# Query/key product rebuilt from split-precision F32R operands, with its own patch staging buffer, split steps on two engines and new semaphores

A Trainium2 kernel in raw Bass, reviewed for correctness before it was run.

## The reference

~~~python
import numpy as np
import jax
import jax.numpy as jnp
def _softmax(x, axis=-1):
    return jax.nn.softmax(x, axis=axis)
def _gelu(x):
    return jax.nn.gelu(x, approximate=True)
def _silu(x):
    return jax.nn.silu(x)
def _sigmoid(x):
    return jax.nn.sigmoid(x)
def _layernorm(x, axis=-1, eps=1e-05):
    m = jnp.mean(x, axis=axis, keepdims=True)
    v = jnp.var(x, axis=axis, keepdims=True)
    return (x - m) / jnp.sqrt(v + eps)
def _scatter_add(tgt, idx, src, axis=0):
    return tgt.at[idx].add(src)
def _segment_sum(src, seg, n):
    return jax.ops.segment_sum(src, seg, n)
kernel_name = 'mk_vit_tower_postln_d1_tok_img256_r4_6442ec'
def setup_inputs(seed: int=0):
    np.random.seed(seed)
    _w = jnp.asarray
    def _rec_inputs():
        import jax
        import jax.numpy as jnp
        _rk = jax.random.key(seed)
        x = -0.000395706 + 0.999959 * jax.random.normal(jax.random.fold_in(_rk, 1), (32, 1, 224, 224), jnp.float32)
        return x
    x = _rec_inputs()
    def _L0_tok_setup():
        import jax, jax.numpy as jnp
        import numpy as np
        IMAGE_SIZE = 224
        PATCH_SIZE = 7
        EMBED_DIM = 64
        NUM_PATCHES = (IMAGE_SIZE // PATCH_SIZE) ** 2
        PATCH_DIM = PATCH_SIZE ** 2
        key = jax.random.key(seed)
        kx, kw, kb, kp = jax.random.split(key, 4)
        x = jax.random.normal(kx, (64, 1, IMAGE_SIZE, IMAGE_SIZE), dtype=jnp.float32)
        bound = 1.0 / np.sqrt(PATCH_DIM)
        W = jax.random.uniform(kw, (EMBED_DIM, PATCH_DIM), minval=-bound, maxval=bound, dtype=jnp.float32)
        b = jax.random.uniform(kb, (EMBED_DIM,), minval=-bound, maxval=bound, dtype=jnp.float32)
        pos = jax.random.uniform(kp, (1, NUM_PATCHES, EMBED_DIM), dtype=jnp.float32)
        return {'x': x, 'W': W, 'b': b, 'pos': pos}
    _L0_tok_all = _L0_tok_setup()
    _L0_tok_in = {k: v for k, v in _L0_tok_all.items() if k in ('W', 'b', 'pos')}
    del _L0_tok_all
    def _L0_attn_setup():
        import jax, jax.numpy as jnp
        import numpy as np
        import math
        B, S, D = (4, 1024, 64)
        key = jax.random.key(seed)
        ks = jax.random.split(key, 9)
        s = 1.0 / math.sqrt(D)
        return {'src': jax.random.normal(ks[0], (B, S, D), dtype=jnp.float32), 'Wq': jax.random.normal(ks[1], (D, D), dtype=jnp.float32) * s, 'bq': jax.random.normal(ks[2], (D,), dtype=jnp.float32) * s, 'Wk': jax.random.normal(ks[3], (D, D), dtype=jnp.float32) * s, 'bk': jax.random.normal(ks[4], (D,), dtype=jnp.float32) * s, 'Wv': jax.random.normal(ks[5], (D, D), dtype=jnp.float32) * s, 'bv': jax.random.normal(ks[6], (D,), dtype=jnp.float32) * s, 'Wo': jax.random.normal(ks[7], (D, D), dtype=jnp.float32) * s, 'bo': jax.random.normal(ks[8], (D,), dtype=jnp.float32) * s}
    _L0_attn_all = _L0_attn_setup()
    _L0_attn_in = {k: v for k, v in _L0_attn_all.items() if k in ('Wq', 'bq', 'Wk', 'bk', 'Wv', 'bv', 'Wo', 'bo')}
    del _L0_attn_all
    def _L0_ffn_setup():
        import math
        import jax, jax.numpy as jnp
        import numpy as np
        CAPACITY_FACTOR = 1.25
        key = jax.random.key(seed)
        ks = jax.random.split(key, 5)
        B, L, D, F, E = (8, 2048, 64, 256, 8)
        h = jax.random.normal(ks[0], (B, L, D), dtype=jnp.float32)
        gate_w = jax.random.normal(ks[1], (D, E), dtype=jnp.float32) * 0.02
        gate_b = jnp.zeros((E,), dtype=jnp.float32)
        w1 = jax.random.normal(ks[2], (E, D, F), dtype=jnp.float32) * (1.0 / math.sqrt(D))
        b1 = jnp.zeros((E, F), dtype=jnp.float32)
        w2 = jax.random.normal(ks[3], (E, F, D), dtype=jnp.float32) * (1.0 / math.sqrt(F))
        b2 = jnp.zeros((E, D), dtype=jnp.float32)
        return {'h': h, 'gate_w': gate_w, 'gate_b': gate_b, 'w1': w1, 'b1': b1, 'w2': w2, 'b2': b2}
    _L0_ffn_all = _L0_ffn_setup()
    _L0_ffn_in = {k: v for k, v in _L0_ffn_all.items() if k in ('gate_w', 'gate_b', 'w1', 'b1', 'w2', 'b2')}
    del _L0_ffn_all
    return {'x': x, 'L0_tok_W': _L0_tok_in['W'], 'L0_tok_b': _L0_tok_in['b'], 'L0_tok_pos': _L0_tok_in['pos'], 'L0_attn_Wq': _L0_attn_in['Wq'], 'L0_attn_bq': _L0_attn_in['bq'], 'L0_attn_Wk': _L0_attn_in['Wk'], 'L0_attn_bk': _L0_attn_in['bk'], 'L0_attn_Wv': _L0_attn_in['Wv'], 'L0_attn_bv': _L0_attn_in['bv'], 'L0_attn_Wo': _L0_attn_in['Wo'], 'L0_attn_bo': _L0_attn_in['bo'], 'L0_ffn_gate_w': _L0_ffn_in['gate_w'], 'L0_ffn_gate_b': _L0_ffn_in['gate_b'], 'L0_ffn_w1': _L0_ffn_in['w1'], 'L0_ffn_b1': _L0_ffn_in['b1'], 'L0_ffn_w2': _L0_ffn_in['w2'], 'L0_ffn_b2': _L0_ffn_in['b2']}
def reference(x, L0_tok_W, L0_tok_b, L0_tok_pos, L0_attn_Wq, L0_attn_bq, L0_attn_Wk, L0_attn_bk, L0_attn_Wv, L0_attn_bv, L0_attn_Wo, L0_attn_bo, L0_ffn_gate_w, L0_ffn_gate_b, L0_ffn_w1, L0_ffn_b1, L0_ffn_w2, L0_ffn_b2):
    import jax
    import jax.numpy as jnp
    def _L0_tok_ref(x, W, b, pos):
        import jax, jax.numpy as jnp
        import numpy as np
        IMAGE_SIZE = 224
        PATCH_SIZE = 7
        EMBED_DIM = 64
        NUM_PATCHES = (IMAGE_SIZE // PATCH_SIZE) ** 2
        PATCH_DIM = PATCH_SIZE ** 2
        B = x.shape[0]
        p = PATCH_SIZE
        n = IMAGE_SIZE // p
        patches = x.reshape(B, n, p, n, p).transpose(0, 1, 3, 2, 4).reshape(B, n * n, p * p)
        out = jnp.einsum('bnd,ed->bne', patches, W) + b + pos
        return out
    def _L0_attn_ref(src, Wq, bq, Wk, bk, Wv, bv, Wo, bo):
        import jax, jax.numpy as jnp
        import numpy as np
        import math
        B, S, D = (4, 1024, 64)
        q = src @ Wq.T + bq
        k = src @ Wk.T + bk
        v = src @ Wv.T + bv
        row_mask = (q[:, :, 0] != 0) & (k[:, :, 0] != 0)
        mask = row_mask[:, :, None]
        scale = 1.0 / math.sqrt(D)
        scores = jnp.einsum('bid,bjd->bij', q, k) * scale
        scores = jnp.where(mask, scores, jnp.float32(-1000000000.0))
        prob = jax.nn.softmax(scores, axis=-1)
        prob = jnp.where(mask, prob, 0.0)
        out = jnp.einsum('bij,bjd->bid', prob, v)
        return out @ Wo.T + bo
    def _L0_ffn_ref(h, gate_w, gate_b, w1, b1, w2, b2):
        import math
        import jax, jax.numpy as jnp
        import numpy as np
        CAPACITY_FACTOR = 1.25
        B, L, D = h.shape
        E = gate_w.shape[1]
        T = B * L
        C = max(1, math.ceil(CAPACITY_FACTOR * T / E))
        x = h.reshape(T, D)
        logits = x @ gate_w + gate_b
        probs = jax.nn.softmax(logits, axis=-1)
        idx = jnp.argmax(probs, axis=-1)
        prb = jnp.take_along_axis(probs, idx[:, None], axis=1)[:, 0]
        one_hot = jax.nn.one_hot(idx, E, dtype=jnp.float32)
        pos = (jnp.cumsum(one_hot, axis=0) * one_hot).sum(-1).astype(jnp.int32) - 1
        kept = pos < C
        pos_safe = jnp.where(kept, pos, C)
        buf = jnp.zeros((E, C, D), dtype=h.dtype).at[idx, pos_safe].set(x, mode='drop')
        hmid = jax.nn.relu(jnp.einsum('ecd,edf->ecf', buf, w1) + b1[:, None, :])
        ybuf = jnp.einsum('ecf,efd->ecd', hmid, w2) + b2[:, None, :]
        pos_g = jnp.minimum(pos, C - 1)
        y_tok = ybuf[idx, pos_g] * (prb * kept)[:, None]
        y = y_tok.reshape(B, L, D)
        y = jnp.nan_to_num(y, nan=0.0, posinf=10000.0, neginf=-10000.0)
        return y
    h = _L0_tok_ref(x, L0_tok_W, L0_tok_b, L0_tok_pos)
    h = _layernorm(h + _L0_attn_ref(h, L0_attn_Wq, L0_attn_bq, L0_attn_Wk, L0_attn_bk, L0_attn_Wv, L0_attn_bv, L0_attn_Wo, L0_attn_bo), axis=-1)
    h = _layernorm(h + _L0_ffn_ref(h, L0_ffn_gate_w, L0_ffn_gate_b, L0_ffn_w1, L0_ffn_b1, L0_ffn_w2, L0_ffn_b2), axis=-1)
    return h
_drawn_inputs = setup_inputs
def setup_inputs(seed=0):
    import zlib
    import numpy as np
    out = dict(_drawn_inputs(seed))
    spreads = {'L0_ffn_gate_b': (0.0, 0.1), 'L0_ffn_b1': (0.0, 0.8), 'L0_ffn_b2': (0.0, 0.8)}
    factors = {'L0_attn_bq': 4.446, 'L0_attn_bk': 8.0}
    for name, (base, spread) in spreads.items():
        noise = np.random.default_rng([zlib.crc32(name.encode()), seed]).standard_normal(out[name].shape)
        drawn = base * np.exp(spread * noise) if base else spread * noise
        out[name] = jnp.asarray(drawn.astype(out[name].dtype))
    for name, factor in factors.items():
        out[name] = (out[name] * factor).astype(out[name].dtype)
    return out
~~~

## The kernel before

This version passed the check below.

Parts that the change does not touch are left out, as marked.

~~~python
from contextlib import ExitStack
import numpy as np
import concourse.bass as bass
from concourse import mybir
F32 = mybir.dt.float32
F32R = mybir.dt.float32r
BF16 = mybir.dt.bfloat16
U32 = mybir.dt.uint32
ALU = mybir.AluOpType
ACT = mybir.ActivationFunctionType
AX = mybir.AxisListType
NB = 32
S = 1024
D = 64
PATCH = 49
P = 128
NT = S // P
T = NB * S
E = 8
FF = 256
CAP = -(-5 * T // (4 * E))
SLOTS = E * CAP
EPS = 1e-5
FAR = float(1 << 20)
FMAX = 3.4028235e38
ROW = D + 2
KTOK = D + 1 + PATCH
KA = D + 1
CG = D + E
GH = CG + 2
GP = D - 1 + GH
GT = CG + 1
HALF = 512
CH = 1024
NCH = CAP // CH
NIN = 5
HB = FF // P
WIDE = (P, P, 1, E, E, NT, E)
DEEP = (KTOK, D, D, D, E, 1, KA)
AI = 20
NINIT = SLOTS // P // AI
def build(nc, x, posT, wqk, wide, deep, w1, w2, b2, out):
    slots = nc.dram_tensor("slots", (SLOTS, ROW), F32, kind="Internal").ap()
    with ExitStack() as ctx:
        def sb(name, shape, dt=F32):
            return ctx.enter_context(nc.sbuf_tensor(name, shape, dt))
        def ps(name, shape):
            return ctx.enter_context(nc.psum_tensor(name, shape, F32))
        def sem(name):
            return ctx.enter_context(nc.semaphore(name))
        def views(tile, widths):
            at, parts = 0, []
            for w in widths:
                parts.append(tile[:, at:at + w])
                at += w
            return parts
        c_wide = sb("c_wide", [P, sum(WIDE)])
        c_deep = sb("c_deep", [D, sum(DEEP)])
        c_id, c_strict, c_sum, c_desc, c_slot0, c_tok, c_gb = views(c_wide, WIDE)
        w_t, c_centre, w_v, w_oT, w_g, w_bv, w_bl = views(c_deep, DEEP)
        c_half = sb("c_half", [P, NT])
        c_neg = sb("c_neg", [E, E])
        id16 = sb("id16", [P, P], BF16)
        strict16 = sb("strict16", [P, P], BF16)
        ones16 = sb("ones16", [P, P], BF16)
        w_e = sb("w_e", [KA, KTOK])
        w_qk = sb("w_qk", [KA, 2 * D])
        w_oTp = sb("w_oTp", [D, D])
        w_cg = sb("w_cg", [D, CG])
        w_lj = sb("w_lj", [D, P])
        w_all = sb("w_all", [KA, GP])
        w_qkx = sb("w_qkx", [KTOK, 2 * D])
        w_px = sb("w_px", [KTOK, GP])
        w_j = sb("w_j", [P, GT])
        init = sb("init", [P, AI, ROW])
        xt = sb("xt", [P, 2, S])
        hi = [sb(f"hi{i}", [P, S], F32R) for i in range(2)]
        lo = [sb(f"lo{i}", [P, S], F32R) for i in range(2)]
        mQ = [sb(f"mQ{i}", [P, S], F32R) for i in range(2)]
        sK = [sb(f"sK{i}", [P, S], F32R) for i in range(2)]
        mR = [sb(f"mR{i}", [P, S], F32R) for i in range(2)]
        sR = [sb(f"sR{i}", [P, S], F32R) for i in range(2)]
        mx = sb("mx", [P, 2, NT])
        pT = [sb(f"pT{i}", [P, S]) for i in range(4)]
        vv = sb("vv", [P, 2, NT, D])
        hh = sb("hh", [P, 2, NT, GH])
        uu = sb("uu", [P, S])
        rs = sb("rs", [P, NT])
        kz = sb("kz", [P, NT])
        mk = sb("mk", [P, NT])
        rm = sb("rm", [P, NT])
        tt = sb("tt", [P, NT, CG])
        uc = sb("uc", [P, NT, CG])
        sq = sb("sq", [P, NT, D])
        vs = sb("vs", [P, NT])
        ve = sb("ve", [P, 2, NT])
        vr = sb("vr", [P, NT])
# ... lines 98 to 117 left out
        o0 = sb("o0", [P, 2, NT, D])
        b_w1 = sb("b_w1", [KA, 2, FF])
        b_w2 = sb("b_w2", [P, 2, HB, D])
        b_b2 = sb("b_b2", [P, 2, D])
# ... lines 122 to 138 left out
        b_ix = sb("b_ix", [P, NIN, NT], U32)
        p_misc = ps("p_misc", [P, 2, HALF])
        p_sm = ps("p_sm", [P, 2, HALF])
        p_st = ps("p_st", [P, 2, HALF])
        p_u = ps("p_u", [P, 2, HALF])
        def flat(t):
            return t[:, :, :].rearrange("p a b -> p (a b)")
# ... lines 146 to 149 left out
        def per_token(ap, n):
            return ap.unsqueeze(2).broadcast_to([P, NT, n])
        def per_column(ap, n):
            return ap.unsqueeze(1).broadcast_to([P, NT, n])
        slots_c = slots.rearrange("(c p j) w -> c p j w", p=P, j=NT)
        slots_i = slots.rearrange("(k p a) w -> k p (a w)", p=P, a=AI)
        out_rows = out.rearrange("b s d -> (b s) d")
        p_y = [p_misc[:, i, :].rearrange("p (j d) -> p j d", d=D) for i in range(2)]
        turned = tiles(p_misc, GT)
        p_pos = p_sm[:, 1, 0:NT * E].rearrange("p (j e) -> p j e", e=E)
        w_loaded = sem("w_loaded")
        x_loaded = [sem(f"x_loaded{i}") for i in range(2)]
        spread = [sem(f"spread{i}") for i in range(2)]
        init_stored = sem("init_stored")
        o0_stored = [sem(f"o0_stored{i}") for i in range(2)]
        scattered = [sem(f"scattered{i}") for i in range(2)]
        const_set = sem("const_set")
        pool_set = sem("pool_set")
        setup_v = sem("setup_v")
        setup_p = sem("setup_p")
        qk_done = sem("qk_done")
        hi_ready = sem("hi_ready")
        lo_ready = sem("lo_ready")
        v_done = sem("v_done")
        v_ready = sem("v_ready")
        sm_done = sem("sm_done")
        max_done = sem("max_done")
        mt_done = sem("mt_done")
        shift_ready = sem("shift_ready")
        st_done = sem("st_done")
        exp_done = sem("exp_done")
        pv_done = sem("pv_done")
        u_ready = sem("u_ready")
        turn_done = sem("turn_done")
        tail_v = sem("tail_v")
        t_ready = sem("t_ready")
        tail_g = sem("tail_g")
        uc_ready = sem("uc_ready")
        sq_ready = sem("sq_ready")
        vs_ready = sem("vs_ready")
        rstd_ready = sem("rstd_ready")
# ... lines 191 to 214 left out
        POOL_SET = 2
        GS = 13
        NW = 5
        def of_parity(n, p, per):
            return (per // 2) * n + per - (per // 2) * p
        def run_windows(eng, step):
# ... lines 221 to 229 left out
        def max_place(n, j):
            return p_st if isinstance(n, int) and n == 0 and j % 2 else p_sm
        def after(eng, s, value):
            if not isinstance(value, int) or value > 0:
                eng.wait_ge(s, value)
        def wait_apart(eng, s, value):
            if not isinstance(value, int):
                value = eng.lower_val(value)
                eng.wait_ge(w_loaded, 16 * NW)
            if not isinstance(value, int) or value > 0:
                eng.wait_ge(s, value)
        def run_pairs(eng, step):
            step(0, True, False)
            with eng.Fori(1, E // 2 - 1) as i:
                step(i, False, False)
            step(E // 2 - 1, False, True)
        def chunk_in(i, m):
            return 16 * (2 * NCH // NIN) * i + 16 * (m // NIN) + 16
        block = ctx.enter_context(nc.Block())
        @block.sync
        def _(sp):
            for dst, src in ((c_deep[:, :], deep), (w_qk[:, :], wqk), (c_wide[:, :], wide),
                             (xt[0:D, 0, :], posT), (xt[0:D, 1, :], posT)):
                sp.dma_start(dst, src).then_inc(w_loaded, 16)
            for p in range(2):
                sp.dma_start(xt[KA:KTOK, p, :], x[p, :, :]).then_inc(x_loaded[p], 16)
            def store_default(n, p):
                sp.wait_ge(o0_ready, n + 1)
                sp.dma_start(out[n, :, :].rearrange("(p j) d -> p j d", j=NT), o0[:, p, :, :])\
                    .then_inc(o0_stored[p], 16)
            def load_patches(n, p):
                sp.wait_ge(v_done, 2 * n - 2)
                sp.dma_start(xt[KA:KTOK, p, :], x[n, :, :]).then_inc(x_loaded[p], 16)
            def step(b, par, has):
                if has(3) and has(0):
                    load_patches(b + 3, 1 - par)
                if has(2):
                    sp.wait_ge(hi_ready, b + 3)
                    sp.wait_ge(lo_ready, b + 3)
                    if has(0):
                        sp.wait_ge(st_done, NT * b + NT)
                    for dst, src in ((mQ[par][0:D, :], hi[par][0:D, :]), (mQ[par][D:P, :], hi[par][0:D, :]),
                                     (sK[par][0:D, :], hi[par][D:P, :]), (sK[par][D:P, :], lo[par][D:P, :]),
                                     (mR[par][0:D, :], lo[par][0:D, :]), (sR[par][0:D, :], hi[par][D:P, :])):
                        sp.dma_start(dst.bitcast(F32), src.bitcast(F32)).then_inc(spread[par], 16)
                if has(3) and has(1) and not has(0):
                    load_patches(b + 3, 1 - par)
                if has(-1) and has(0):
                    store_default(b - 1, 1 - par)
            run_windows(sp, step)
            def load_expert(e, q):
                sp.dma_start(b_w1[:, q, :], w1[e, :, :]).then_inc(e_loaded[q], 16)
                sp.dma_start(b_w2[:, q, :, :], w2[e, :, :, :]).then_inc(e_loaded[q], 16)
                sp.dma_start(b_b2[:, q, :], b2[e, :, :]).then_inc(e_loaded[q], 16)
            def load_chunk(c, r):
                sp.dma_start(b_in[:, r, :, :], slots_c[c, :, :, :]).then_inc(c_loaded[r], 16)
            load_expert(0, 0)
            load_expert(1, 1)
            for p in range(2):
                sp.wait_ge(scattered[p], 16 * NT * NB // 2)
            for c in range(NIN):
                load_chunk(c, c)
            store_default(NB - 1, (NB - 1) % 2)
            def pair(i, first, last):
                for m in range(2 * NCH):
                    if not (last and m + NIN >= 2 * NCH):
                        sp.wait_ge(b_o_ready, 2 * NCH * i + m + 1)
                        load_chunk(2 * NCH * i + m + NIN, m % NIN)
                    if not last and m % NCH == NCH - 1:
                        load_expert(2 * i + 2 + m // NCH, m // NCH)
            run_pairs(sp, pair)
            for p in range(2):
                sp.wait_ge(o0_stored[p], 16 * NB // 2)
            for r in range(NIN):
                sp.wait_ge(b_scattered[r], 16 * NT * E * NCH // NIN)
        @block.tensor
        def _(pe):
            pe.wait_ge(w_loaded, 16 * NW)
            pe.wait_ge(setup_v, 1)
            pe.matmul(p_misc[0:D, 0, 0:D], w_v[:, :], w_oTp[:, :], start=True, stop=True)
            pe.matmul(p_misc[0:D, 1, 0:E], c_centre[:, :], w_g[:, :], start=True, stop=True)
            pe.matmul(p_sm[0:D, 0, 0:1], w_oTp[:, :], w_bv[:, :], start=True, stop=True)\
                .then_inc(setup_p, 1)
            pe.wait_ge(setup_v, 2)
            pe.matmul(p_st[0:KA, 0, 0:CG], w_bl[:, :], w_cg[:, :], start=True, stop=True)
            pe.matmul(p_st[:, 1, 0:CG], w_lj[:, :], w_cg[:, :], start=True, stop=True)\
                .then_inc(setup_p, 1)
            pe.matmul(p_u[0:KTOK, 0, 0:2 * D], w_e[:, :], w_qk[:, :], start=True, stop=True)
            pe.wait_ge(setup_v, 3)
            pe.matmul(p_u[0:KTOK, 1, 0:GP], w_e[:, :], w_all[:, :], start=True, stop=True)\
                .then_inc(setup_p, 1)
            pe.wait_ge(setup_v, 4)
            def qk_product(n, p):
                pe.wait_ge(x_loaded[p], of_parity(n, p, 16))
                if isinstance(n, int) and n == 1:
                    pe.wait_ge(lo_ready, 1)
                after(pe, v_ready, 2 * n - 2)
                for a in range(2):
                    last = pe.matmul(p_misc[:, a, :], w_qkx[:, :],
                                     xt[0:KTOK, p, a * HALF:(a + 1) * HALF], start=True, stop=True)
                last.then_inc(qk_done, 1)
            def project(n, p, r, qk_next):
                if r == 0:
                    if qk_next:
                        pe.wait_ge(lo_ready, n + 2)
                    after(pe, t_ready, n - 1)
                else:
                    pe.wait_ge(v_ready, 2 * n + 1)
                for j in range(4):
                    t = 4 * r + j
                    last = pe.matmul(p_misc[:, j // 2, (j % 2) * GP:(j % 2 + 1) * GP],
                                     xt[0:KTOK, p, t * P:(t + 1) * P], w_px[:, :], start=True, stop=True)
                last.then_inc(v_done, 1)
            def max_scores(n, p, j):
                if j == 0:
                    pe.wait_ge(spread[p], of_parity(n, p, 96))
                    after(pe, shift_ready, n)
                    after(pe, pos_read, n - 2)
                after(pe, max_done, j - 1 if isinstance(n, int) and n == 0 else NT * n + j)
                for a in range(2):
                    last = pe.matmul(max_place(n, j)[:, a, :], mQ[p][:, j * P:(j + 1) * P],
                                     sK[p][:, a * HALF:(a + 1) * HALF], start=True, stop=True)
                last.then_inc(sm_done, 1)
            def max_turn(n, p):
                wait_apart(pe, max_done, NT * n + NT)
                pe.transpose(p_sm[0:NT, 0, 0:P], mx[:, p, :], c_id[:, :]).then_inc(mt_done, 1)
            def scores(n, p, k):
# ... lines 357 to 359 left out
                for a in range(2):
                    pe.matmul(p_st[:, a, :], sK[p][:, k * P:(k + 1) * P],
                              mQ[p][:, a * HALF:(a + 1) * HALF], start=True, stop=False)
                for a in range(2):
                    last = pe.matmul(p_st[:, a, :], sR[p][0:D + NT, k * P:(k + 1) * P],
                                     mR[p][0:D + NT, a * HALF:(a + 1) * HALF], start=False, stop=True)
                last.then_inc(st_done, 1)
            def weighted_sum(n, p, r, halves=(0, 1)):
                if r == 0:
# ... lines 369 to 371 left out
                for a in halves:
                    for k in (2 * r, 2 * r + 1):
                        c = D * (k % 2)
                        last = pe.matmul(p_u[c:c + D, a, :], vv[:, p, k, :],
                                         pT[k % 4][:, a * HALF:(a + 1) * HALF],
                                         start=(r == 0), stop=(r == 3))
                if 1 in halves:
                    last.then_inc(pv_done, 1)
            def turn_sums(n, qk_next):
                pe.wait_ge(u_ready, n + 1)
# ... lines 382 to 385 left out
                for j in range(NT):
                    last = pe.matmul(p_misc[:, j // 4, (j % 4) * GT:(j % 4 + 1) * GT],
                                     uu[:, j * P:(j + 1) * P], w_j[:, :], start=True, stop=True)
                last.then_inc(turn_done, 1)
            def positions(n):
                pe.wait_ge(oh_ready, n + 1)
                after(pe, tail_g, GS * n)
                pe.wait_ge(max_done, NT * min(n + 3, NB) if isinstance(n, int) else NT * n + 3 * NT)
                pe.matmul(p_pos, ones16[:, :], per_column(acc[:, :], E), start=True, stop=False)
                for j in range(NT):
                    pe.matmul(p_pos[:, j:NT, :], id16[:, :],
                              oh[:, j, :].unsqueeze(1).broadcast_to([P, NT - j, E]),
                              start=False, stop=False, skip_group_check=j > 0)
                pe.matmul(p_pos, strict16[:, :], per_column(ohs[:, :], E), start=False, stop=True)\
                    .then_inc(pos_done, 1)
            def step(b, par, has):
# ... lines 402 to 408 left out
                for k in range(NT):
                    if has(0):
                        scores(b, par, k)
                    if has(-1):
                        if k == 0:
                            weighted_sum(b - 1, q, 3)
                        if k == 1:
                            turn_sums(b - 1, has(2))
                    if k == 2 and has(0):
                        weighted_sum(b, par, 0, (0,))
                    if has(1):
# ... lines 420 to 430 left out
            def rows_turn(i, m):
# ... lines 432 to 434 left out
                for j in range(NT):
                    last = pe.transpose(p_st[0:D, j // 4, (j % 4) * P:(j % 4 + 1) * P],
                                        b_in[:, r, j, 0:D], c_id[:, :])
                last.then_inc(b_t_done, 1)
            def hidden(c, q):
                pe.wait_ge(b_xT_ready, c + 1)
                for f in range(HB):
                    after(pe, b_relu, HB * c - HB + f + 1)
                    for a in range(2):
                        last = pe.matmul((p_sm, p_u)[f][:, a, :], b_w1[:, q, f * P:(f + 1) * P],
                                         b_xT[0:KA, a * HALF:(a + 1) * HALF], start=True, stop=True)
                    last.then_inc(b_h_done, 1)
            def pair(i, first, last):
                for m in range(2 * NCH):
                    c, q = 2 * NCH * i + m, m // NCH
                    if m % NCH == 0:
                        pe.wait_ge(e_loaded[q], 48 * (i + 1))
                    hidden(c, q)
                    if not (last and m == 2 * NCH - 1):
                        rows_turn(i, m + 1)
                    pe.wait_ge(b_relu, HB * c + HB)
                    after(pe, b_y_read, c - 1)
                    for j in range(NT):
                        for f in range(HB):
                            mm = pe.matmul(p_y[m % 2][:, j, :], b_h[:, f, j * P:(j + 1) * P],
                                           b_w2[:, q, f, :], start=(f == 0), stop=(f == HB - 1))
                    mm.then_inc(b_y_done, 1)
            def keep_warm(n):
                for a in range(n):
                    pe.matmul(p_u[:, a % 2, :], c_id[:, :], pT[0][:, 0:HALF], start=True, stop=True)
            pe.wait_ge(tail_g, GS * NB)
            keep_warm(12)
            rows_turn(0, 0)
            keep_warm(1)
            run_pairs(pe, pair)
        @block.scalar
        def _(act):
            act.wait_ge(setup_v, 4)
            def qk_high(n, p):
                act.wait_ge(qk_done, n + 1)
                if not isinstance(n, int) or n >= 2:
                    act.wait_ge(spread[p], of_parity(n - 2, p, 96))
                act.activation(hi[p][:, :], flat(p_misc), ACT.Copy).then_inc(hi_ready, 1)
            def v_copy(n, p, r):
                act.wait_ge(v_done, 2 * n + r + 1)
                if r == 0:
                    after(act, pv_done, 4 * n - 4)
                    after(act, uc_ready, n - 1)
                pv = p_misc[:, :, 0:2 * GP].rearrange("p a (t c) -> p a t c", c=GP)
                t = slice(4 * r, 4 * r + 4)
                act.activation(vv[:, p, t, 0:D - 1].rearrange("p (a t) c -> p a t c", a=2),
                               pv[:, :, :, 0:D - 1], ACT.Copy)
                act.activation(hh[:, p, t, :].rearrange("p (a t) c -> p a t c", a=2),
                               pv[:, :, :, D - 1:GP], ACT.Copy).then_inc(v_ready, 1)
            def exponent(n, k):
                act.wait_ge(st_done, NT * n + k + 1)
                after(act, pv_done, 4 * n + k // 2 - 1)
                act.activation(pT[k % 4][:, :], flat(p_st), ACT.Exp).then_inc(exp_done, 1)
            def u_copy(n):
                act.wait_ge(pv_done, 4 * n + 4)
                after(act, turn_done, n)
                act.activation(uu[:, :], flat(p_u), ACT.Copy).then_inc(u_ready, 1)
            def square(n):
                act.wait_ge(uc_ready, n + 1)
                after(act, vs_ready, n)
                act.activation(sq[:, :, :], uc[:, :, 0:D], ACT.Square).then_inc(sq_ready, 1)
            def gate_exp(n):
                act.wait_ge(gap_ready, n + 1)
                after(act, prob_ready, n)
                act.activation(ex[:, :, :], ld[:, :, :], ACT.Exp).then_inc(ex_ready, 1)
            def step(b, par, has):
                q = 1 - par
                if has(2):
                    qk_high(b + 2, par)
                for k in range(NT):
                    if k == 1 and has(-1):
                        u_copy(b - 1)
                    if has(0):
                        exponent(b, k)
                    if k == 3 and has(-1):
                        square(b - 1)
                    if k == 7 and has(-1):
                        gate_exp(b - 1)
                    if k in (3, 6) and has(1):
                        v_copy(b + 1, q, k // 6)
            run_windows(act, step)
            def xT_copy(c):
                act.wait_ge(b_t_done, c + 1)
                after(act, b_h_done, HB * c)
                act.activation(b_xT[0:D, :], flat(p_st)[0:D, :], ACT.Copy).then_inc(b_xT_ready, 1)
            def squares(c):
                act.wait_ge(b_c_ready, c + 1)
                act.activation(b_sq[:, :, :], b_c[:, :, :], ACT.Square).then_inc(b_sq_ready, 1)
            def deviation(c):
                act.wait_ge(b_vs_ready, c + 1)
                act.activation(b_sd[:, :], b_vs[:, :], ACT.Sqrt, bias=b_eps[:, 0:1], scale=1.0 / D)\
                    .then_inc(b_sd_ready, 1)
            def pair(i, first, last):
                for m in range(2 * NCH):
                    c = 2 * NCH * i + m
                    after(act, b_y_done, c)
                    for f in range(HB):
                        act.wait_ge(b_h_done, HB * c + f + 1)
                        act.activation(b_h[:, f, :], flat((p_sm, p_u)[f]), ACT.Relu)\
                            .then_inc(b_relu, 1)
                    lag = 1 if first and m < 3 else 2
                    if first and m < 3:
                        xT_copy(c + 1)
                    if not (first and m in (0, 3)):
                        squares(c - lag)
                    if not (first and m < 3 or last and m == 2 * NCH - 1):
                        xT_copy(c + 1)
                    if not (first and m in (0, 3)):
                        deviation(c - lag)
            act.wait_ge(pool_set, POOL_SET)
            xT_copy(0)
            run_pairs(act, pair)
            for c in range(E * NCH - 2, E * NCH):
                squares(c)
                deviation(c)
        @block.vector
        def _(dve):
            links = [1]
            def link(ins):
                links[0] += 1
                ins.then_inc(set_link, 1)
                dve.wait_ge(set_link, links[0])
            dve.memset(xt[D:KA, :, :], 1.0)
            dve.memset(b_xT[D:KA, :], 1.0)
            dve.memset(vv[:, :, :, D - 1:D], 1.0)
            for p in range(2):
                dve.memset(sR[p][D:D + NT, :].bitcast(F32), 1.0)
            dve.memset(ones16[:, :], 1.0)
            dve.memset(c_half[:, :], -0.5)
            dve.memset(w_all[:, :], 0.0)
            dve.memset(w_e[D:KA, :], 0.0).then_inc(set_link, 1)
            dve.wait_ge(set_link, 1)
            dve.memset(w_e[D:KA, D:KA], 1.0)
            dve.memset(b_eps[:, :], EPS)
            dve.memset(b_big[:, 0, :], 1e4)
            dve.memset(b_big[:, 1, :], -1e4)
            dve.memset(b_big[:, 2, :], 0.0)
            dve.memset(acc[:, :], 0.0).then_inc(const_set, 1)
            dve.wait_ge(const_set, 1)
            dve.wait_ge(w_loaded, 16 * NW)
            dve.tensor_scalar(w_oTp[:, :], w_oT[:, :], w_oT[:, D - 1:D], None, ALU.subtract)\
                .then_inc(setup_v, 1)
            dve.tensor_copy(w_e[0:D, :], w_t[:, :])
            dve.tensor_copy(id16[:, :], c_id[:, :])
            dve.tensor_copy(strict16[:, :], c_strict[:, :])
            dve.tensor_scalar(c_neg[:, :], c_id[0:E, 0:E], -1.0, None, ALU.mult)
            dve.tensor_copy(w_all[:, GP - 2:GP - 1], w_qk[:, 0:1])
            dve.tensor_copy(w_all[:, GP - 1:GP], w_qk[:, D:D + 1])
            dve.tensor_copy(w_j[:, GT - 1:GT], c_sum[:, :])
            dve.tensor_copy(w_cg[:, 0:D], c_centre[:, :])
            dve.tensor_copy(w_lj[:, 0:D], c_id[0:D, 0:D])
            link(dve.tensor_copy(w_lj[:, D:P], c_id[0:D, 0:D]))
            dve.wait_ge(setup_p, 1)
            dve.tensor_copy(w_all[0:D, 0:D - 1], p_misc[0:D, 0, 0:D - 1])
            dve.tensor_copy(w_cg[:, D:CG], p_misc[0:D, 1, 0:E])
            dve.tensor_copy(w_lj[:, D - 1:D], p_sm[0:D, 0, 0:1])
            dve.tensor_copy(w_lj[:, P - 1:P], p_sm[0:D, 0, 0:1]).then_inc(setup_v, 1)
            dve.wait_ge(setup_p, 2)
            dve.tensor_copy(w_all[:, D - 1:D - 1 + CG], p_st[0:KA, 0, 0:CG])
            dve.tensor_copy(w_j[:, 0:CG], p_st[:, 1, 0:CG]).then_inc(setup_v, 1)
            dve.wait_ge(setup_p, 3)
            dve.tensor_scalar(w_qkx[:, 0:D], p_u[0:KTOK, 0, 0:D], D ** -0.5, None, ALU.mult)
            dve.tensor_copy(w_qkx[:, D:2 * D], p_u[0:KTOK, 0, D:2 * D])
            dve.tensor_copy(w_px[:, :], p_u[0:KTOK, 1, 0:GP]).then_inc(setup_v, 1)
            def qk_low(n, p):
                dve.wait_ge(hi_ready, n + 1)
                if not isinstance(n, int) or n >= 2:
                    dve.wait_ge(spread[p], of_parity(n - 2, p, 96))
                dve.tensor_tensor(lo[p][:, :], flat(p_misc), hi[p][:, :].bitcast(F32), ALU.subtract)\
                    .then_inc(lo_ready, 1)
            def row_max(n, p, j):
                dve.wait_ge(sm_done, NT * n + j + 1)
                if j == 0:
                    after(dve, mt_done, n - 1)
                dve.tensor_reduce(mx[:, p, j:j + 1], flat(max_place(n, j)), AX.X, ALU.max).then_inc(max_done, 1)
            def shift(n, p):
                dve.wait_ge(mt_done, n + 1)
                after(dve, st_done, NT * n - NT)
                dve.tensor_tensor(
                    mR[p][D:D + NT, :].rearrange("p (b c) -> p b c", c=P),
                    p_sm[0:NT, 0, 0:P].unsqueeze(1).broadcast_to([NT, NT, P]),
                    c_neg[:, :].unsqueeze(2).broadcast_to([NT, NT, P]), ALU.mult).then_inc(shift_ready, 1)
            TS = 3
            def attend(n, p):
                def step(i, ins):
# ... lines 625 to 650 left out
            def gate_gaps(n):
                after(dve, ex_ready, n)
                dve.tensor_tensor(ld[:, :, :], lb[:, :, :], per_token(lm[:, :], E), ALU.subtract)\
                    .then_inc(gap_ready, 1)
                dve.wait_ge(gap_ready, n + 1)
# ... lines 656 to 665 left out
            def probability(n, p):
                dve.wait_ge(ex_ready, n + 1)
                gate_step(n, 7, dve.tensor_reduce(se[:, :], ex[:, :, :], AX.X, ALU.add))
                after(dve, scattered[p], of_parity(n - 2, p, 16 * NT) if not isinstance(n, int) or n >= 2
                      else 0)
                dve.reciprocal(rows[:, p, :, D], se[:, :]).then_inc(prob_ready, 1)
# ... lines 672 to 676 left out
                dve.wait_ge(pos_read, n + 1)
                gate_step(n, 9, dve.tensor_tensor(pb[:, :, :], pa[:, :, :],
                                                  per_column(c_slot0[:, :], E), ALU.add))
                gate_step(n, 10, dve.tensor_tensor(pc[:, :, :], pb[:, :, :], oh[:, :, :], ALU.mult))
                gate_step(n, 11, dve.tensor_reduce(si[:, :], pc[:, :, :], AX.X, ALU.add))
                gate_step(n, 12, dve.tensor_copy(idx[:, p, :], si[:, :]))
                with nc.allow_low_precision("counts up to 256"):
                    gate_step(n, 13, dve.tensor_tensor(acc[:, :], acc[:, :], ohs[:, :], ALU.add))
            def step(b, par, has):
                q = 1 - par
                if has(0):
                    shift(b, par)
                if has(-2):
                    probability(b - 2, par)
                    slot_index(b - 2, par)
                if has(2):
                    qk_low(b + 2, par)
                for j in range(NT):
                    if has(1):
                        row_max(b + 1, q, j)
                    if has(-1):
                        if j == 1:
                            attend(b - 1, q)
                        if j == 3:
                            sum_squares(b - 1)
                        if j == 5:
                            gate_logits(b - 1)
                        if j == 6:
                            gate_gaps(b - 1)
                        if j == 7:
                            gate_choice(b - 1)
            run_windows(dve, step)
            BS = 10
            BP = 4
            def expert_out(i, m):
                q = m // NCH % 2
                wait_apart(dve, b_y_done, 2 * NCH * i + m + 1)
                wait_apart(dve, e_loaded[q], 48 * (i + m // (2 * NCH)) + 48)
                dve.tensor_tensor(b_y[:, m % 2, :, :], p_y[m % 2], per_column(b_b2[:, q, :], D), ALU.add)\
                    .then_inc(b_y_read, 1)
            def chunk(i, m, start, end, base):
# ... lines 718 to 751 left out
                if not start:
                    wait_apart(dve, b_tail, mm_at)
                    dve.tensor_tensor(b_c[:, :, :], b_u[:, :, :], per_token(b_mm[:, :], D), ALU.subtract)\
                        .then_inc(b_c_ready, 1)
                if not end:
                    two_at = replace(1, one_at)
                if not start:
                    if not (isinstance(i, int) and i == 0 and m < NIN):
                        wait_apart(dve, b_scattered[r], 16 * NT * ((2 * NCH // NIN) * i + m // NIN))
                    count(dve.tensor_copy(b_ix[:, r, :], b_in[:, r, :, D + 1]))
# ... lines 762 to 765 left out
                if not start:
# ... lines 767 to 769 left out
                    dve.tensor_tensor(b_o[:, r, :, :], b_c[:, :, :], per_token(b_rs[:, :], D), ALU.mult)\
                        .then_inc(b_o_ready, 1)
            chunk(0, -1, True, False, 0)
            def pair(i, first, last):
                for m in range(2 * NCH):
                    base = BP + BS * (2 * NCH * i + m)
                    if first and m < 2:
                        chunk(i, m, False, True, base)
                        chunk(i, m, True, False, base + BS - BP)
                    else:
                        chunk(i, m, False, last and m == 2 * NCH - 1, base)
            run_pairs(dve, pair)
        @block.gpsimd
        def _(pool):
# ... lines 784 to 787 left out
            for k in range(NINIT):
                if k == 0:
                    pool.wait_ge(x_loaded[1], 16)
                elif k == 5:
                    pool.wait_ge(spread[1], 96)
                elif k == 8:
                    pool.wait_ge(exp_done, 1)
                pool.dma_start(slots_i[k, :, :], init[:, :, :].rearrange("p a w -> p (a w)"))\
                    .then_inc(init_stored, 16)
            pool.wait_ge(w_loaded, 16 * NW)
            pool.wait_ge(const_set, 1)
            pool.wait_ge(init_stored, 16 * NINIT)
            PS = 7
# ... lines 801 to 810 left out
            def normalize(n, p):
# ... lines 812 to 815 left out
                if not isinstance(n, int) or n >= 2:
                    pool.wait_ge(scattered[p], of_parity(n - 2, p, 16 * NT))
                pool.tensor_tensor(rows[:, p, :, 0:D], uc[:, :, 0:D], per_token(rstd[:, :], D), ALU.mult)
                counted(n, 3, pool.tensor_copy(rows[:, p, :, D + 1], c_tok[:, :]))
            def default_rows(n, p):
# ... lines 821 to 823 left out
                if not isinstance(n, int) or n >= 2:
                    wait_apart(pool, o0_stored[p], of_parity(n - 2, p, 16))
                pool.tensor_tensor(o0[:, p, :, :], uc[:, :, 0:D], per_token(rst2[:, :], D), ALU.mult)\
                    .then_inc(o0_ready, 1)
# ... lines 828 to 837 left out
            def step(b, par, has):
# ... lines 839 to 845 left out
                if has(-1):
                    normalize(b - 1, 1 - par)
                if has(-2) and not full:
                    scatter(b - 2, par, range(6, NT))
                if has(-1) and full:
                    default_rows(b - 1, 1 - par)
                elif has(-2) and not has(-1):
                    default_rows(b - 2, par)
            run_windows(pool, step)
            for p in range(2):
                pool.wait_ge(o0_stored[p], 16 * NB // 2)
            def pair(i, first, last):
                for m in range(2 * NCH):
                    wait_apart(pool, b_o_ready, 2 * NCH * i + m + 1)
# ... lines 860 to 864 left out
_INS = ["x", "posT", "wqk", "wide", "deep", "w1", "w2", "b2"]
def kernel(x, L0_tok_W, L0_tok_b, L0_tok_pos, L0_attn_Wq, L0_attn_bq, L0_attn_Wk, L0_attn_bk, L0_attn_Wv,
# ... lines 867 to 902 left out
    for name in _INS:
        a = np.ascontiguousarray(arrays[name])
        given[f"in_{name}"] = a
        args.append(nc.dram_tensor(f"in_{name}", a.shape, mybir.dt.from_np(a.dtype), kind="ExternalInput").ap())
    out = nc.dram_tensor("out_0", (NB, S, D), F32, kind="ExternalOutput").ap()
# ... lines 908 to 911 left out
~~~

## The change

The combined query/key projection used a plain fp32 matmul on the token tile `xt`. The change splits both the weights and the token tile into a rounded F32R high part and an F32R remainder, then accumulates high·high, high·low and low·high in PSUM, which keeps close to fp32 accuracy at the faster F32R rate. The position rows are split once; each image reloads only its patch rows into `xr`. ScalarE makes the high part and VectorE the low part one window before the product needs them, while `xt` remains for the value and gate projection.

~~~diff
--- before.py
+++ after.py
@@ -69,12 +69,17 @@
         w_cg = sb("w_cg", [D, CG])
         w_lj = sb("w_lj", [D, P])
         w_all = sb("w_all", [KA, GP])
         w_qkx = sb("w_qkx", [KTOK, 2 * D])
+        w_qkh = sb("w_qkh", [KTOK, 2 * D], F32R)
+        w_qkl = sb("w_qkl", [KTOK, 2 * D], F32R)
         w_px = sb("w_px", [KTOK, GP])
         w_j = sb("w_j", [P, GT])
         init = sb("init", [P, AI, ROW])
         xt = sb("xt", [P, 2, S])
+        xr = sb("xr", [P, S])
+        xh = sb("xh", [P, S], F32R)
+        xl = sb("xl", [P, S], F32R)
         hi = [sb(f"hi{i}", [P, S], F32R) for i in range(2)]
         lo = [sb(f"lo{i}", [P, S], F32R) for i in range(2)]
         mQ = [sb(f"mQ{i}", [P, S], F32R) for i in range(2)]
         sK = [sb(f"sK{i}", [P, S], F32R) for i in range(2)]
@@ -166,8 +171,11 @@
         const_set = sem("const_set")
         pool_set = sem("pool_set")
         setup_v = sem("setup_v")
         setup_p = sem("setup_p")
+        raw_loaded = sem("raw_loaded")
+        xh_ready = sem("xh_ready")
+        xl_ready = sem("xl_ready")
         qk_done = sem("qk_done")
         hi_ready = sem("hi_ready")
         lo_ready = sem("lo_ready")
         v_done = sem("v_done")
@@ -252,16 +260,20 @@
                              (xt[0:D, 0, :], posT), (xt[0:D, 1, :], posT)):
                 sp.dma_start(dst, src).then_inc(w_loaded, 16)
             for p in range(2):
                 sp.dma_start(xt[KA:KTOK, p, :], x[p, :, :]).then_inc(x_loaded[p], 16)
+            sp.dma_start(xr[KA:KTOK, :], x[1, :, :]).then_inc(raw_loaded, 16)
             def store_default(n, p):
                 sp.wait_ge(o0_ready, n + 1)
                 sp.dma_start(out[n, :, :].rearrange("(p j) d -> p j d", j=NT), o0[:, p, :, :])\
                     .then_inc(o0_stored[p], 16)
             def load_patches(n, p):
                 sp.wait_ge(v_done, 2 * n - 2)
                 sp.dma_start(xt[KA:KTOK, p, :], x[n, :, :]).then_inc(x_loaded[p], 16)
             def step(b, par, has):
+                if has(4):
+                    sp.wait_ge(xl_ready, b + 4)
+                    sp.dma_start(xr[KA:KTOK, :], x[b + 4, :, :]).then_inc(raw_loaded, 16)
                 if has(3) and has(0):
                     load_patches(b + 3, 1 - par)
                 if has(2):
                     sp.wait_ge(hi_ready, b + 3)
@@ -319,18 +331,20 @@
             pe.matmul(p_u[0:KTOK, 1, 0:GP], w_e[:, :], w_all[:, :], start=True, stop=True)\
                 .then_inc(setup_p, 1)
             pe.wait_ge(setup_v, 4)
             def qk_product(n, p):
-                pe.wait_ge(x_loaded[p], of_parity(n, p, 16))
+                pe.wait_ge(xl_ready, n + 1)
                 if isinstance(n, int) and n == 1:
                     pe.wait_ge(lo_ready, 1)
                 after(pe, v_ready, 2 * n - 2)
-                for a in range(2):
-                    last = pe.matmul(p_misc[:, a, :], w_qkx[:, :],
-                                     xt[0:KTOK, p, a * HALF:(a + 1) * HALF], start=True, stop=True)
+                for w, part in ((w_qkh, xh), (w_qkh, xl), (w_qkl, xh)):
+                    for a in range(2):
+                        last = pe.matmul(p_misc[:, a, :], w[:, :], part[0:KTOK, a * HALF:(a + 1) * HALF],
+                                         start=(w is w_qkh and part is xh), stop=(w is w_qkl))
                 last.then_inc(qk_done, 1)
             def project(n, p, r, qk_next):
                 if r == 0:
+                    pe.wait_ge(x_loaded[p], of_parity(n, p, 16))
                     if qk_next:
                         pe.wait_ge(lo_ready, n + 2)
                     after(pe, t_ready, n - 1)
                 else:
@@ -468,14 +482,22 @@
             keep_warm(1)
             run_pairs(pe, pair)
         @block.scalar
         def _(act):
+            act.wait_ge(const_set, 1)
+            act.wait_ge(w_loaded, 16 * NW)
+            act.wait_ge(x_loaded[0], 16)
+            act.activation(xh[0:KTOK, :], xt[0:KTOK, 0, :], ACT.Copy).then_inc(xh_ready, 1)
             act.wait_ge(setup_v, 4)
             def qk_high(n, p):
                 act.wait_ge(qk_done, n + 1)
                 if not isinstance(n, int) or n >= 2:
                     act.wait_ge(spread[p], of_parity(n - 2, p, 96))
                 act.activation(hi[p][:, :], flat(p_misc), ACT.Copy).then_inc(hi_ready, 1)
+            def split_high(n):
+                act.wait_ge(raw_loaded, 16 * n)
+                act.wait_ge(qk_done, n)
+                act.activation(xh[D:KTOK, :], xr[D:KTOK, :], ACT.Copy).then_inc(xh_ready, 1)
             def v_copy(n, p, r):
                 act.wait_ge(v_done, 2 * n + r + 1)
                 if r == 0:
                     after(act, pv_done, 4 * n - 4)
@@ -508,8 +530,10 @@
                     qk_high(b + 2, par)
                 for k in range(NT):
                     if k == 1 and has(-1):
                         u_copy(b - 1)
+                    if k == 1 and has(3):
+                        split_high(b + 3)
                     if has(0):
                         exponent(b, k)
                     if k == 3 and has(-1):
                         square(b - 1)
@@ -559,8 +583,9 @@
                 links[0] += 1
                 ins.then_inc(set_link, 1)
                 dve.wait_ge(set_link, links[0])
             dve.memset(xt[D:KA, :, :], 1.0)
+            dve.memset(xr[D:KA, :], 1.0)
             dve.memset(b_xT[D:KA, :], 1.0)
             dve.memset(vv[:, :, :, D - 1:D], 1.0)
             for p in range(2):
                 dve.memset(sR[p][D:D + NT, :].bitcast(F32), 1.0)
@@ -598,10 +623,20 @@
             dve.tensor_copy(w_all[:, D - 1:D - 1 + CG], p_st[0:KA, 0, 0:CG])
             dve.tensor_copy(w_j[:, 0:CG], p_st[:, 1, 0:CG]).then_inc(setup_v, 1)
             dve.wait_ge(setup_p, 3)
             dve.tensor_scalar(w_qkx[:, 0:D], p_u[0:KTOK, 0, 0:D], D ** -0.5, None, ALU.mult)
-            dve.tensor_copy(w_qkx[:, D:2 * D], p_u[0:KTOK, 0, D:2 * D])
+            link(dve.tensor_copy(w_qkx[:, D:2 * D], p_u[0:KTOK, 0, D:2 * D]))
+            link(dve.tensor_copy(w_qkh[:, :], w_qkx[:, :]))
+            dve.tensor_tensor(w_qkl[:, :], w_qkx[:, :], w_qkh[:, :].bitcast(F32), ALU.subtract)
             dve.tensor_copy(w_px[:, :], p_u[0:KTOK, 1, 0:GP]).then_inc(setup_v, 1)
+            dve.wait_ge(xh_ready, 1)
+            dve.tensor_tensor(xl[0:KTOK, :], xt[0:KTOK, 0, :], xh[0:KTOK, :].bitcast(F32), ALU.subtract)\
+                .then_inc(xl_ready, 1)
+            def split_low(n):
+                dve.wait_ge(xh_ready, n + 1)
+                dve.wait_ge(qk_done, n)
+                dve.tensor_tensor(xl[D:KTOK, :], xr[D:KTOK, :], xh[D:KTOK, :].bitcast(F32), ALU.subtract)\
+                    .then_inc(xl_ready, 1)
             def qk_low(n, p):
                 dve.wait_ge(hi_ready, n + 1)
                 if not isinstance(n, int) or n >= 2:
                     dve.wait_ge(spread[p], of_parity(n - 2, p, 96))
@@ -693,8 +728,10 @@
                     qk_low(b + 2, par)
                 for j in range(NT):
                     if has(1):
                         row_max(b + 1, q, j)
+                    if j == 0 and has(3):
+                        split_low(b + 3)
                     if has(-1):
                         if j == 1:
                             attend(b - 1, q)
                         if j == 3:
~~~

## The check

The check is the build for the chip, then a run in the instruction-level simulator with its race detector on. The run must end, and the outputs must be finite and agree with the reference within bounds. The ways it can end:

A. it passes
B. a data race: two accesses to the same memory (SBUF, PSUM or DRAM) that nothing orders, a PSUM bank conflict among them
C. a semaphore race: a wait that different increments can meet, or an increment or clear that is not ordered with a wait and can change what the wait sees
D. deadlock or hang: instructions wait on each other for ever, whether the build finds the cycle, the simulator stops, or the run times out
E. NaN or inf turns up in an output or on the way
F. wrong values: finite, but they differ from the reference by more than the check allows
G. a read of memory that was never written or still holds another tile's data, or an access out of bounds
H. the build refuses the kernel: no space, an operand or instruction that the hardware rules do not allow, or a check of the builder such as low-precision accumulation
I. the chip stops the program with an error

## The review, before the run

Windows are taken to start at b = -2. `qk_high(b + 2)` must cover image 0, and images 0 and 1 are preloaded.

**xr.** The queue on sync writes it; ScalarE and VectorE read it.
- The load of image n waits `sp.wait_ge(xl_ready, b + 4)`, that is xl_ready >= n, so `split_low(n-1)` has finished. That step waited on `xh_ready`, so `split_high(n-1)` has finished too.
- `raw_loaded` gets 16 from image 1 and 16 for each of images 2..31, 496 in all. `split_high(n)` waits 16n, and the last wait is 496. Only one load is in flight at a time, so partial increments cannot mix.
- Row 64 is set by `dve.memset(xr[D:KA, :], 1.0)` before `const_set`, which ScalarE awaits. The DMA touches only rows 65..113.

**xh and xl.**
- `split_high(n)` waits `qk_done` >= n. Product n-1 had waited `xl_ready` >= n, so both PE and `split_low(n-1)` are finished with the old `xh`.
- `split_low(n)` waits `xh_ready` >= n+1 and `qk_done` >= n before it overwrites `xl`.
- `xl_ready` totals 1 + 31 = 32, matching the wait for image 31.
- Rows 0..63 come from the first full split and stay valid because posT is the same for every image. Rows 0..113 are all written; PE reads no more.

**xt.** The patch wait moved into `project` at r == 0, now the first PE reader. Its overwrite is still held by `v_done` >= 2n-2. The initial ScalarE and VectorE reads of slot 0 precede `xl_ready` = 1, hence product 0, `project(0)` and the reload of image 2.

**Setup.** `links` starts at 1. The existing link takes it to 2, the new ones to 3 and 4, each with its own increment. They cover `w_qkx` to `w_qkh` to `w_qkl`; the Trainium skill's "VectorE: DVE Perf Modes" says such same-engine reads need a semaphore. The `w_px` copy's `setup_v` increment follows them all. ScalarE makes the first `xh` before waiting for `setup_v` 4, so VectorE's wait on `xh_ready` does not close a cycle.

**Deadlock.**
- In window b, VectorE blocks in `split_low(b+3)` after `row_max(b+1, 0)`. It needs ScalarE's k == 1 step, which follows `exponent(b,0)` and `u_copy(b-1)`.
- Those need `shift(b)`, already issued on VectorE, and PE's k == 0 work. PE at k == 1 needs `exponent(b,0)`, `row_max(b+1,0)`, `lo_ready` b+3 and `u_ready`, all earlier.
- `raw_loaded` for b+3 comes from sync's window b-1, gated by `split_low(b+2)` in window b-1 and by `store_default(b-3)`.
- Sync's new wait in window b holds back `spread(b+2)` and `load_patches(b+3)`, which are first needed in windows b+1 and b+2.
- At b = -2, `xl_ready` >= 2 needs only the initial load of image 1 and product 0.

**Loop bound.** This place deserves least trust, because the body of `run_windows` is not shown. The body uses offsets -2..3, so a pairwise loop starting at even b = 2 must end by b = 27. Then b+4 = 31 is in range. An odd start, ending at 28, would read x[32].

**PSUM.** The two halves are separate banks. Each starts once (`w_qkh`, `xh`) and stops once (`w_qkl`). The skill's "PSUM — Partial Sum Buffer" says a start clears the whole bank, and nothing else is open there. The v_ready/lo_ready guards remain.

**Hardware rules.** VectorE's two SBUF inputs both start at partition 64, or both at 0. F32R outputs from ScalarE and VectorE already exist as `hi` and `lo`. New SBUF is about 13 KiB per partition on an estimated 165 to 180, against about 208 usable (the skill's "SBUF — State Buffer").

**Numerics.** The dropped low·low term is second order, the same scheme `scores` uses. The mask and gate columns stay fp32 through `w_px`. A near-tie in the gate could flip, but the error is near fp32 rounding.

Chances: A 88, B 2, C 1, D 2, E 0.5, F 3, G 1.5, H 2, I 0.
Forecast: A.

## The result

The version passed the check.

## Which parts matter

Each of these was run through the same check:

- the change without its part at lines 264 to 329 (from `if has(3) and has(0):`) of the kernel before: failed with a data race ("RaceCondition: Single-core race (core 0) / WRITE(xh) without proper synchronization with prior op READ(xh) which is DVE instruction #39, but this WRITE is only synchronized with DVE instructions through #38. / Prior Instruction I-4163 : DVE TensorTensor wait:S[xh_ready]>=1 out=[dt.float32r@xl_set:[[1024, 114], [1, 1024]]] in=[dt.float32@xt_set:[[2048, 114], [1, 1024]], dt.float32@xh_set:[[1024, 114], [1, 1024]]] op=AluOpType.subtract  update:S[xl_ready]++1")
- the change without its part at lines 563 to 697 (from `dve.memset(b_xT[D:KA, :], 1.0)`) of the kernel before: deadlocked ("DeadlockException: Deadlock detected! / simulate(): machine quiescent with 29 timeline(s) still parked — deadlock: /   core 0 I-3155: parked on SemWait { wait: SyncWait { sync_type: semaphore, id: 117, ant_name: Some("qk_done"), wait_mode: sem_ge_imm, wait_value: Some(1), wait_reg: None }, receive_overhead_ns: 8 }")

## Why

The change forms a ring over one copy each of `xr`, `xh` and `xl`. Each link in it rests on a semaphore.

**xh: overwrite against VectorE's read.** ScalarE's `split_high` waits only on `raw_loaded` and `act.wait_ge(qk_done, n)`. It does not wait on VectorE directly. VectorE's read is covered because the product begins with `pe.wait_ge(xl_ready, n + 1)`, so `qk_done` >= n implies `xl_ready` >= n. From image 2 on, `raw_loaded` >= 16n implies it as well, because the reload of image n waits for the same count. For image 1, whose load is not gated, the product's wait is the cover.

The first left-out run bears this out for image 1. Its part takes in the reload under `if has(4):` and the change of `qk_product`, which then reads `xt` without waiting on `xl_ready`. The tool reports "WRITE(xh) without proper synchronization with prior op READ(xh)". The prior instruction has `wait:S[xh_ready]>=1`, 114 partitions and `update:S[xl_ready]++1`, which is the first low split from `xt[0:KTOK, 0, :]` (64 + 1 + 49 = 114 rows). With PE's wait gone, `qk_done` says nothing about that read.

**xl: the producer of the new semaphore.** Without the VectorE part, nothing increments `xl_ready`. In code order, PE reaches `qk_product(0)` after `setup_v` 4, which the `w_px` copy still supplies. ScalarE reaches `qk_high(0)`, its first wait on `qk_done`, before any `split_high`. PE, the holder, can then never pass `xl_ready` >= 1, and ScalarE waits for it at `qk_done` >= 1.

The printed wait has that semaphore and value. It fits `qk_high(0)`: with `split_low` gone, ScalarE is the only engine seen waiting on `qk_done`. The tool counts 29 parked timelines and prints one, so PE's own wait is inferred.

**xl: overwrite against PE's read.** `split_low` waits for `qk_done` >= n, so product n-1 is finished. Its wait on `xh_ready` >= n+1 already implies this, because `split_high(n)` waited for the same count. Whether the explicit wait could go was not run.

**xr: reload against both splits.** `sp.wait_ge(xl_ready, b + 4)` holds image b+4 until `split_low(b+3)` is done, and that step followed `split_high(b+3)`. The increments are 16 for image 1 and 16 for each of images 2 to 31, 496 in all, which equals the last `split_high` wait of 16 · 31. A wait one lower would let the DMA overwrite `xr` while it is read; not run.

**Constant rows.** Rows 0 to 63 of `xh` and `xl` come from the first split and hold the two parts of `posT`, which is the same for every image. Row 64 of `xr` is set before `const_set`. The DMA starts at `KA`, so it leaves that row alone.

**Accumulation.** `start=(w is w_qkh and part is xh)` starts each bank once and `stop=(w is w_qkl)` ends it once. On a chip, a start on every pass would keep only the last of the three products; not run.

**Setup.** The two new `link` calls order `w_qkx`, `w_qkh` and `w_qkl` on VectorE.

Both left-out parts are large. They show that the PE wait and the VectorE producer matter. They do not test the `raw_loaded` waits, the links, the moved `x_loaded` wait or the low-order passes one by one. The pass shows that the values met the bounds, but not by what margin or what the split gains in speed.

## On a chip

The pass leaves open how the chip rounds F32R operands and how near the error comes to a gate tie or to the bounds; nothing shown gives F32R precision. It also leaves open whether the three passes cost less than the fp32 product, since no timing is shown.

## The review in hindsight

The forecast was right. The deciding step was: "Product n-1 had waited `xl_ready` >= n, so both PE and `split_low(n-1)` are finished with the old `xh`." It found that VectorE's read is ordered with ScalarE's overwrite by way of PE. For image 1 no other wait shown orders them; from image 2 on the reload's wait on `xl_ready` does so too, which the review did not note. The first left-out run raced at exactly that place, on the first low split.

The deadlock section also started from the right chain at the first window: image 1's load and product 0. The second left-out run shows that product 0 never completed once nothing incremented `xl_ready`.

Two points were weaker. The SBUF total of "165 to 180" was an estimate that the printed allocations do not fully support; the pass shows that the kernel fits, not the total. The loop bound rested on a parity argument because the body of `run_windows` is not printed, and the review said so. It also did not note that the `qk_done` wait in `split_low` repeats what `xh_ready` already implies.

## What to carry to other kernels

When one engine overwrites a buffer that two others read, check whether its waits cover both readers, the first overwrite included. Here, at the first overwrite, one reader was covered only because the other waited on it first, and removing the part with that wait gave a race. When a consumer moves to a new semaphore, find the increment for its very first trip: without the producer, the first product never completed and the machine stopped.
